# Input blocking for the grouped convolution moved from TensorE transposes to ScalarE reorders plus SBUF-to-SBUF DMAs, with the startup and first-tile schedule rearranged

A Trainium2 kernel in raw Bass, reviewed for correctness before it was run.

## The reference

~~~python
import numpy as np
import jax
import jax.numpy as jnp
def _softmax(x, axis=-1):
    return jax.nn.softmax(x, axis=axis)
def _gelu(x):
    return jax.nn.gelu(x, approximate=True)
def _silu(x):
    return jax.nn.silu(x)
def _sigmoid(x):
    return jax.nn.sigmoid(x)
def _layernorm(x, axis=-1, eps=1e-05):
    m = jnp.mean(x, axis=axis, keepdims=True)
    v = jnp.var(x, axis=axis, keepdims=True)
    return (x - m) / jnp.sqrt(v + eps)
def _scatter_add(tgt, idx, src, axis=0):
    return tgt.at[idx].add(src)
def _segment_sum(src, seg, n):
    return jax.ops.segment_sum(src, seg, n)
kernel_name = 'mk_adaln_ffn_d1_seqx_r4_00b0e8'
def setup_inputs(seed: int=0):
    np.random.seed(seed)
    _w = jnp.asarray
    def _rec_inputs():
        import jax
        import jax.numpy as jnp
        _rk = jax.random.key(seed)
        x = -0.000125 + 0.9999 * jax.random.normal(jax.random.fold_in(_rk, 1), (32, 64, 1024), jnp.float32)
        _lenS = 64 - jax.random.randint(jax.random.fold_in(_rk, 7), (32,), 0, max(1, 64 // 4) + 1, jnp.int32)
        _lenS2 = 64 - jax.random.randint(jax.random.fold_in(_rk, 8), (32,), 0, max(1, 64 // 4) + 1, jnp.int32)
        cond_128 = 0.0061147 + 1.02565 * jax.random.normal(jax.random.fold_in(_rk, 11), (32, 128), jnp.float32)
        fside_S_0 = -0.022604 + 0.987366 * jax.random.normal(jax.random.fold_in(_rk, 12), (64,), jnp.float32)
        return (x, cond_128, fside_S_0)
    x, cond_128, fside_S_0 = _rec_inputs()
    def _L0_cond_setup():
        import jax, jax.numpy as jnp
        import numpy as np
        from jax import lax
        N, C_IN, L = (32, 64, 1024)
        C_OUT, K, GROUPS = (64, 9, 4)
        C_DIM, PAD, STRIDE = (128, 4, 1)
        key = jax.random.key(seed)
        k1, k2, k3, k4, k5 = jax.random.split(key, 5)
        x = jax.random.normal(k1, (N, C_IN, L), dtype=jnp.float32)
        c = jax.random.normal(k2, (N, C_DIM), dtype=jnp.float32)
        weight = jax.random.normal(k3, (C_OUT, C_IN // GROUPS, K), dtype=jnp.float32)
        c_weight = jax.random.normal(k4, (C_OUT, C_DIM), dtype=jnp.float32)
        bias = jax.random.normal(k5, (C_OUT,), dtype=jnp.float32)
        return {'x': x, 'c': c, 'weight': weight, 'c_weight': c_weight, 'bias': bias}
    _L0_cond_all = _L0_cond_setup()
    _L0_cond_in = {k: v for k, v in _L0_cond_all.items() if k in ('weight', 'c_weight')}
    del _L0_cond_all
    def _L0_ffn_setup():
        import jax, jax.numpy as jnp
        import numpy as np
        SCALE = 16.0 / 8.0
        key = jax.random.key(seed)
        ks = jax.random.split(key, 6)
        B, S, IN, OUT, E, R = (4, 512, 1024, 1024, 4, 8)
        x = jax.random.normal(ks[0], (B, S, IN), dtype=jnp.float32)
        W = jax.random.normal(ks[1], (OUT, IN), dtype=jnp.float32) * 0.02
        b = jax.random.normal(ks[2], (OUT,), dtype=jnp.float32) * 0.02
        A = jax.random.normal(ks[3], (E, R, IN), dtype=jnp.float32) * 0.02
        Bm = jax.random.normal(ks[4], (E, OUT, R), dtype=jnp.float32) * 0.02
        Wr = jax.random.normal(ks[5], (E, IN), dtype=jnp.float32) * 0.02
        return {'x': x, 'W': W, 'b': b, 'A': A, 'Bm': Bm, 'Wr': Wr}
    _L0_ffn_all = _L0_ffn_setup()
    _L0_ffn_in = {k: v for k, v in _L0_ffn_all.items() if k in ('W', 'b', 'A', 'Bm', 'Wr')}
    del _L0_ffn_all
    return {'x': x, 'cond_128': cond_128, 'fside_S_0': fside_S_0, 'L0_cond_weight': _L0_cond_in['weight'], 'L0_cond_c_weight': _L0_cond_in['c_weight'], 'L0_ffn_W': _L0_ffn_in['W'], 'L0_ffn_b': _L0_ffn_in['b'], 'L0_ffn_A': _L0_ffn_in['A'], 'L0_ffn_Bm': _L0_ffn_in['Bm'], 'L0_ffn_Wr': _L0_ffn_in['Wr']}
def reference(x, cond_128, fside_S_0, L0_cond_weight, L0_cond_c_weight, L0_ffn_W, L0_ffn_b, L0_ffn_A, L0_ffn_Bm, L0_ffn_Wr):
    import jax
    import jax.numpy as jnp
    def _L0_cond_ref(x, c, weight, c_weight, bias):
        import jax, jax.numpy as jnp
        import numpy as np
        from jax import lax
        N, C_IN, L = (32, 64, 1024)
        C_OUT, K, GROUPS = (64, 9, 4)
        C_DIM, PAD, STRIDE = (128, 4, 1)
        out = lax.conv_general_dilated(x, weight, window_strides=(STRIDE,), padding=[(PAD, PAD)], dimension_numbers=('NCH', 'OIH', 'NCH'), feature_group_count=GROUPS)
        ctx = jnp.einsum('nd,od->no', c, c_weight)
        out = out + ctx[:, :, None] + bias[None, :, None]
        return out
    def _L0_ffn_ref(x, W, b, A, Bm, Wr):
        import jax, jax.numpy as jnp
        import numpy as np
        SCALE = 16.0 / 8.0
        base_out = jnp.einsum('bsi,oi->bso', x, W) + b
        gates = jax.nn.softmax(jnp.einsum('bsi,ei->bse', x, Wr), axis=-1)
        proj_r = jnp.einsum('bsi,eri->bser', x, A)
        lora_out = jnp.einsum('bser,eor->bseo', proj_r, Bm)
        lora_mix = jnp.einsum('bse,bseo->bso', gates * SCALE, lora_out)
        return base_out + lora_mix
    x = x + _L0_ffn_ref(_L0_cond_ref(x, cond_128, L0_cond_weight, L0_cond_c_weight, fside_S_0), L0_ffn_W, L0_ffn_b, L0_ffn_A, L0_ffn_Bm, L0_ffn_Wr)
    return x
_drawn_inputs = setup_inputs
def setup_inputs(seed=0):
    import zlib
    import numpy as np
    out = dict(_drawn_inputs(seed))
    spreads = {}
    factors = {'L0_ffn_b': 30.598}
    for name, (base, spread) in spreads.items():
        noise = np.random.default_rng([zlib.crc32(name.encode()), seed]).standard_normal(out[name].shape)
        drawn = base * np.exp(spread * noise) if base else spread * noise
        out[name] = jnp.asarray(drawn.astype(out[name].dtype))
    for name, factor in factors.items():
        out[name] = (out[name] * factor).astype(out[name].dtype)
    return out
~~~

## The kernel before

This version passed the check below.

~~~python
from contextlib import ExitStack
import concourse.bass as bass
from concourse import mybir
F32 = mybir.dt.float32
F32R = mybir.dt.float32r
ALU = mybir.AluOpType
ACT = mybir.ActivationFunctionType
AX_X = mybir.AxisListType.X
P = 128
BANK = 512
UNROLL = 2
LORA_SCALE = 2.0
def adaln_ffn(nc, x, cond, bias, conv_w, c_weight, W, b, A, Bm, Wr, out):
    N, C, L = x.shape
    C_OUT, CI, K = conv_w.shape
    COND = cond.shape[1]
    M = W.shape[0]
    EXPERTS, RANK = A.shape[0], A.shape[1]
    G = C // CI
    O = C_OUT // G
    R = L // P
    HALF = R // 2
    PAIR = P // C
    TILES = N // PAIR
    ER = EXPERTS * RANK
    HEAD = EXPERTS + ER
    COLS = HEAD + M
    MT = M // P
    SPLIT = 354
    BOUNDS = [0, SPLIT, 2 * SPLIT, COLS]
    NB = len(BOUNDS) - 1
    GN = PAIR * G
    RB = BANK // P
    assert C == C_OUT and K == 2 * HALF + 1 and R * CI == P and R * O == P and PAIR == 2
    assert G * P == BANK and R == 2 * RB and COLS - 2 * SPLIT <= BANK and TILES % UNROLL == 0
    LAST = TILES - UNROLL
    G_HI, G_HI2, G_LO, ONES = 0, ER, 2 * ER, 3 * ER
    x_rows = x.rearrange("n c l -> (n c) l")
    out_rows = out.rearrange("n c l -> (n c) l")
    with ExitStack() as ctx:
        def sb(name, shape, dt=F32):
            return ctx.enter_context(nc.sbuf_tensor(name, shape, dt))
        def sem(name):
            return ctx.enter_context(nc.semaphore(name))
        x_sb = sb("x_sb", [P, 2, L])
        y_sb = sb("y_sb", [P, 2, M])
        xt = sb("xt", [P, GN, R, CI])
        xp = sb("xp", [P, GN, P + 1])
        h32 = sb("h32", [P, R, P])
        h_hi = sb("h_hi", [P, 2, R, P], F32R)
        h_lo = sb("h_lo", [P, 2, R, P], F32R)
        w_hi = sb("w_hi", [P, R, COLS], F32R)
        w_lo = sb("w_lo", [P, R, COLS], F32R)
        w_nat = sb("w_nat", [P, MT, L])
        head_nat = sb("head_nat", [HEAD, L])
        toep = sb("toep", [P, 2, G, R, O])
        band = sb("band", [C_OUT, R, 2 * R, CI])
        conv_nat = sb("conv_nat", [C_OUT, CI * K])
        cond_nat = sb("cond_nat", [N, COND])
        cw_nat = sb("cw_nat", [C_OUT, COND])
        cond_t = sb("cond_t", [COND, N + C_OUT])
        bias_sb = sb("bias_sb", [N, C_OUT])
        shift = sb("shift", [N, C_OUT])
        shift_diag = sb("shift_diag", [N, N, C_OUT])
        shift_all = sb("shift_all", [P, N * C_OUT])
        ident = sb("ident", [P, P])
        ones = sb("ones", [N, P])
        bm_nat = sb("bm_nat", [P, MT, EXPERTS, RANK])
        b_nat = sb("b_nat", [P, MT])
        up_nat = sb("up_nat", [P, MT, P])
        up = sb("up", [P, M], F32R)
        gate = sb("gate", [P, 8])
        gates = sb("gates", [P, EXPERTS])
        mixed = sb("mixed", [P, ER])
        mix_parts = sb("mix_parts", [P, P])
        mix_t = sb("mix_t", [P, P], F32R)
        ps = ctx.enter_context(nc.psum_tensor("ps", [P, 8, BANK], F32))
        SETUP_BANKS = [NB, NB + 1, NB + 2]
        PREP = 2 * NB
        x_loaded = [sem(f"x_loaded{i}") for i in range(2)]
        x_copied = sem("x_copied")
        y_stored = [sem(f"y_stored{i}") for i in range(2)]
        w_loaded = [sem(f"w_loaded{i}") for i in range(MT)]
        conv_loaded = sem("conv_loaded")
        cond_loaded = sem("cond_loaded")
        head_loaded = sem("head_loaded")
        up_loaded = sem("up_loaded")
        ident_ready = sem("ident_ready")
        pool_step = sem("pool_step")
        band_ready = sem("band_ready")
        edges_ready = sem("edges_ready")
        fill_step = sem("fill_step")
        up_parts = sem("up_parts")
        setup_done = sem("setup_done")
        act_took = sem("act_took")
        dve_took = sem("dve_took")
        w_hi_ready = sem("w_hi_ready")
        diag_ready = sem("diag_ready")
        turned = sem("turned")
        xt_ready = sem("xt_ready")
        blocked = sem("blocked")
        xp_ready = sem("xp_ready")
        conv_done = sem("conv_done")
        h_ready = sem("h_ready")
        h_hi_ready = sem("h_hi_ready")
        h_lo_ready = sem("h_lo_ready")
        head_done = sem("head_done")
        max_ready = sem("max_ready")
        exp_ready = sem("exp_ready")
        gate_step = sem("gate_step")
        mix_ready = sem("mix_ready")
        mix_turned = sem("mix_turned")
        mix_t_ready = sem("mix_t_ready")
        y_done = sem("y_done")
        y_ready = sem("y_ready")
        GATE_STEPS = 5
        SETUP = [("toep", 0), ("toep", 1), ("cond", 0), ("ctx", 0)]
        SETUP += [("shift", i) for i in range(N * C_OUT // BANK)]
        SETUP += [("head", 0)]
        SETUP += [("w", (mt, half)) for mt in range(MT) for half in range(2)]
        SETUP += [("up", 0), ("up", 1)]
        BY_ACT = ("toep", "cond", "shift", "up")
        def place(kind, index):
            return SETUP.index((kind, index))
        def setup_bank(k):
            return ps[:, SETUP_BANKS[k % 3], :]
        def taken(eng, k):
            mine = SETUP[k][0] in BY_ACT
            n = sum((kind in BY_ACT) == mine for kind, _ in SETUP[:k + 1])
            eng.wait_ge(act_took if mine else dve_took, n)
        def uses(t, buf, ago=0):
            return (t - buf - ago) * 8 + 16
        W_NEED = [0] + [-(-(BOUNDS[i + 1] - HEAD) // P) for i in range(NB)]
        def w_groups(i):
            return range(place("w", (W_NEED[i], 0)), place("w", (W_NEED[i + 1] - 1, 1)) + 1)
        block = ctx.enter_context(nc.Block())
        @block.sync
        def _(sp):
            def load_x(u, row):
                sp.dma_start(x_sb[:, u, :], x_rows[bass.ds(row, P), :]).then_inc(x_loaded[u], 16)
            sp.dma_start(conv_nat[:], conv_w.rearrange("o c k -> o (c k)")).then_inc(conv_loaded, 16)
            load_x(0, 0)
            for mt in range(MT):
                sp.dma_start(w_nat[:, mt, :], W[mt * P:(mt + 1) * P, :]).then_inc(w_loaded[mt], 16)
            load_x(1, P)
            def store(buf, row):
                sp.dma_start(out_rows[bass.ds(row, P), :], y_sb[:, buf, :]).then_inc(y_stored[buf], 16)
            def slot(t, u):
                sp.wait_ge(x_copied, t + 1)
                load_x(u, (t + 2) * P)
                sp.wait_ge(y_ready, t + 1)
                store(u, t * P)
            with sp.Fori(0, LAST // UNROLL) as pair:
                for u in range(UNROLL):
                    slot(pair * UNROLL + u, u)
            for u in range(UNROLL):
                sp.wait_ge(y_ready, LAST + u + 1)
                store(u, (LAST + u) * P)
            for buf in range(2):
                sp.wait_ge(y_stored[buf], 16 * TILES // 2)
        @block.gpsimd
        def _(pool):
            nc.gpsimd.memset(ident[:], 0.0).then_inc(pool_step, 1)
            pool.wait_ge(pool_step, 1)
            nc.gpsimd.affine_select(out=ident[:], in_=ident[:], compare_op=ALU.not_equal, fill=1.0,
                                    base=0, pattern=[[-1, P]], channel_multiplier=1).then_inc(ident_ready, 1)
            nc.gpsimd.memset(band[:], 0.0).then_inc(pool_step, 1)
            pool.wait_ge(pool_step, 2)
            pool.wait_ge(conv_loaded, 16)
            for r in range(R):
                last = nc.gpsimd.tensor_copy(band[:, r, r:r + K, :],
                                             conv_nat[:].rearrange("p (c k) -> p k c", k=K))
                last.then_inc(band_ready, 1)
        @block.tensor
        def _(pe):
            def turn(out_ap, in_ap):
                n = in_ap.shape[0]
                return pe.transpose(out_ap, in_ap, ident[0:n, 0:n])
            def turn_x(u, half):
                bank = ps[:, PREP + half, :]
                src = x_sb[:, u, :].rearrange("p (j r) -> p r j", r=R)
                for i in range(RB):
                    last = turn(bank[:, i * P:(i + 1) * P], src[:, half * RB + i, :])
                last.then_inc(turned, 1)
            def block_x(s):
                for g in range(G):
                    last = turn(ps[:, PREP + s, g * P:(g + 1) * P],
                                xt[:, s * G + g, :, :].rearrange("p r c -> p (r c)"))
                last.then_inc(blocked, 1)
            def convolve(s):
                for g in range(G):
                    for i in range(2):
                        last = pe.matmul(ps[:, PREP + s, g * P:(g + 1) * P], xp[:, s * G + g, i:i + P],
                                         toep[:, i, g, :, :].rearrange("p r o -> p (r o)"),
                                         start=(i == 0), stop=(i == 1))
                last.then_inc(conv_done, 1)
            def product(buf, i, rs):
                a, z = BOUNDS[i], BOUNDS[i + 1]
                acc = ps[:, NB * buf + i, 0:z - a]
                for r in rs:
                    for lhs, rhs in ((h_hi, w_hi), (h_hi, w_lo), (h_lo, w_hi)):
                        last = pe.matmul(acc, lhs[:, buf, r, :], rhs[:, r, a:z],
                                         start=(r == 0 and lhs is h_hi and rhs is w_hi),
                                         stop=(r == R - 1 and lhs is h_lo))
                if rs[-1] == R - 1 and i == 0:
                    last.then_inc(head_done, 1)
            def lora_up(buf, t):
                pe.wait_ge(mix_t_ready, t + 1)
                for i in range(NB):
                    a = max(BOUNDS[i], HEAD)
                    z = BOUNDS[i + 1]
                    pe.matmul(ps[:, NB * buf + i, a - BOUNDS[i]:z - BOUNDS[i]], mix_t[:], up[:, a - HEAD:z - HEAD],
                              start=False, stop=True, skip_group_check=True).then_inc(y_done, 1)
            def setup(k):
                kind, index = SETUP[k]
                bank = setup_bank(k)
                if k >= 3:
                    taken(pe, k - 3)
                if kind == "toep":
                    pe.wait_ge(band_ready, R)
                    for r in range(R):
                        src = band[:, r, index * R:(index + 1) * R, :].rearrange("p l c -> p (l c)")
                        last = turn(bank[:, r * C_OUT:(r + 1) * C_OUT], src)
                elif kind == "cond":
                    pe.wait_ge(cond_loaded, 48)
                    turn(bank[:, 0:N], cond_nat[:])
                    last = turn(bank[:, N:N + C_OUT], cw_nat[:])
                elif kind == "ctx":
                    taken(pe, place("cond", 0))
                    last = pe.matmul(bank[0:N, 0:C_OUT], cond_t[:, 0:N], cond_t[:, N:N + C_OUT],
                                     start=True, stop=True)
                elif kind == "shift":
                    if index == 0:
                        pe.wait_ge(diag_ready, 1)
                        pe.wait_ge(edges_ready, 3)
                    n = BANK // C_OUT
                    last = pe.matmul(bank, ones[:], shift_diag[:, index * n:(index + 1) * n, :]
                                     .rearrange("p n o -> p (n o)"), start=True, stop=True)
                elif kind == "head":
                    pe.wait_ge(head_loaded, 32)
                    src = head_nat[:].rearrange("p (j r) -> p r j", r=R)
                    for r in range(R):
                        last = turn(bank[:, r * HEAD:(r + 1) * HEAD], src[:, r, :])
                elif kind == "w":
                    mt, half = index
                    if half == 0:
                        pe.wait_ge(w_loaded[mt], 16)
                    src = w_nat[:, mt, :].rearrange("p (j r) -> p r j", r=R)
                    for i in range(RB):
                        last = turn(bank[:, i * P:(i + 1) * P], src[:, half * RB + i, :])
                elif kind == "up":
                    if index == 0:
                        pe.wait_ge(up_parts, 5)
                    for i in range(MT // 2):
                        last = turn(bank[:, i * P:(i + 1) * P], up_nat[:, index * MT // 2 + i, :])
                last.then_inc(setup_done, 1)
            pe.wait_ge(ident_ready, 1)
            pe.wait_ge(x_loaded[0], 16)
            turn_x(0, 0)
            turn_x(0, 1)
            setup(place("toep", 0))
            setup(place("toep", 1))
            setup(place("cond", 0))
            pe.wait_ge(xt_ready, 2)
            block_x(0)
            block_x(1)
            setup(place("ctx", 0))
            taken(pe, place("toep", 1))
            pe.wait_ge(edges_ready, 2)
            for s in range(2):
                pe.wait_ge(xp_ready, s + 1)
                convolve(s)
            for k in range(place("shift", 0), place("w", (0, 0))):
                setup(k)
            def tile(t, u, first=False, last=False):
                buf, nxt = u, 1 - u
                for i in range(NB):
                    for rs in ((0, 1), (2, 3), (4, 5), (6, 7)):
                        step = (i, rs[0])
                        if first and rs[0] == 0:
                            for k in w_groups(i):
                                setup(k)
                            taken(pe, w_groups(i)[-1])
                        if step == (0, 0):
                            pe.wait_ge(h_lo_ready, t + 1)
                        product(buf, i, rs)
                        if first and step == (2, 4):
                            setup(place("up", 0))
                            setup(place("up", 1))
                        if step == (2, 4):
                            pe.wait_ge(h_ready, 2 * t + 2)
                            pe.wait_ge(mix_ready, t + 1)
                            if not last:
                                pe.wait_ge(h_ready, 2 * t + 4)
                            turn(ps[:, PREP, 0:P], mix_parts[:]).then_inc(mix_turned, 1)
                        if last:
                            continue
                        if step == (0, 0):
                            pe.wait_ge(x_loaded[nxt], uses(t + 1, nxt))
                            if not first:
                                pe.wait_ge(mix_t_ready, t)
                            turn_x(nxt, 0)
                        if step == (0, 2):
                            pe.wait_ge(h_ready, 2 * t + 2)
                            turn_x(nxt, 1)
                        if step == (0, 6):
                            pe.wait_ge(xt_ready, 2 * t + 4)
                            block_x(0)
                            block_x(1)
                        if step == (1, 2):
                            pe.wait_ge(xp_ready, 2 * t + 3)
                            convolve(0)
                        if step == (1, 6):
                            pe.wait_ge(xp_ready, 2 * t + 4)
                            convolve(1)
                if first:
                    taken(pe, place("up", 1))
                lora_up(buf, t)
            tile(0, 0, first=True)
            tile(1, 1)
            with pe.Fori(1, LAST // UNROLL) as pair:
                for u in range(UNROLL):
                    tile(pair * UNROLL + u, u)
            for u in range(UNROLL):
                tile(LAST + u, u, last=(u == UNROLL - 1))
        @block.scalar
        def _(act):
            act.dma_start(cond_nat[:], cond).then_inc(cond_loaded, 16)
            act.dma_start(cw_nat[:], c_weight).then_inc(cond_loaded, 16)
            act.dma_start(bias_sb[:], bias.rearrange("(a o) -> a o", a=1).broadcast_to([N, C_OUT])).then_inc(cond_loaded, 16)
            act.dma_start(head_nat[0:EXPERTS, :], Wr).then_inc(head_loaded, 16)
            act.dma_start(head_nat[EXPERTS:HEAD, :], A.rearrange("e r l -> (e r) l")).then_inc(head_loaded, 16)
            for e in range(EXPERTS):
                act.dma_start(bm_nat[:, :, e, :], Bm[e].rearrange("(m p) r -> p m r", p=P)).then_inc(up_loaded, 16)
            act.dma_start(b_nat[:], b.rearrange("(m p) -> p m", p=P), allow_slow_non_contiguous=True).then_inc(up_loaded, 16)
            def take_blocks(s, n):
                act.wait_ge(blocked, n)
                src = ps[:, PREP + s, :].rearrange("p (g j) -> p g j", g=G)
                nc.scalar.copy(xp[0:P // 2, s * G:(s + 1) * G, 1:P + 1], src[0:P // 2])
                nc.scalar.copy(xp[P // 2:P, s * G:(s + 1) * G, 0:P], src[P // 2:P]).then_inc(xp_ready, 1)
            def copy_x(t, u):
                act.wait_ge(x_loaded[u], uses(t, u))
                if not isinstance(t, int) or t >= 2:
                    act.wait_ge(y_stored[u], uses(t, u, 2))
                nc.scalar.copy(y_sb[:, u, :], x_sb[:, u, :]).then_inc(x_copied, 1)
            def round_h(buf, t):
                act.wait_ge(h_ready, 2 * t + 2)
                nc.scalar.copy(h_hi[:, buf, :, :], h32[:]).then_inc(h_hi_ready, 1)
            def setup(k):
                kind, index = SETUP[k]
                bank = setup_bank(k)
                act.wait_ge(setup_done, k + 1)
                if kind == "toep":
                    nc.scalar.copy(toep[:, index, :, :, :].rearrange("p g r o -> p r g o"),
                                   bank.rearrange("p (r g o) -> p r g o", r=R, g=G)).then_inc(act_took, 1)
                elif kind == "cond":
                    nc.scalar.copy(cond_t[:], bank[:, 0:N + C_OUT]).then_inc(act_took, 1)
                elif kind == "shift":
                    nc.scalar.copy(shift_all[:, index * BANK:(index + 1) * BANK], bank).then_inc(act_took, 1)
                elif kind == "head":
                    nc.scalar.copy(w_hi[:, :, 0:HEAD],
                                   bank[:, 0:R * HEAD].rearrange("p (r c) -> p r c", r=R)).then_inc(w_hi_ready, 1)
                elif kind == "w":
                    mt, half = index
                    a = HEAD + mt * P
                    nc.scalar.copy(w_hi[:, half * RB:(half + 1) * RB, a:a + P],
                                   bank.rearrange("p (r c) -> p r c", r=RB)).then_inc(w_hi_ready, 1)
                elif kind == "up":
                    nc.scalar.copy(up[:, index * BANK:(index + 1) * BANK], bank).then_inc(act_took, 1)
            setup(place("toep", 0))
            setup(place("toep", 1))
            setup(place("cond", 0))
            take_blocks(0, 1)
            take_blocks(1, 2)
            copy_x(0, 0)
            for k in range(place("shift", 0), place("w", (0, 0))):
                setup(k)
            round_h(0, 0)
            for k in w_groups(0):
                setup(k)
            def tile(t, u, first=False, last=False):
                buf = u
                if not last:
                    take_blocks(0, 2 * t + 3)
                    take_blocks(1, 2 * t + 4)
                if first:
                    for k in w_groups(1):
                        setup(k)
                act.wait_ge(max_ready, t + 1)
                nc.scalar.activation(gate[:, 4:4 + EXPERTS], ps[:, NB * buf, 0:EXPERTS], ACT.Exp,
                                     bias=gate[:, 0:1], accum_out=gate[:, 1:2]).then_inc(exp_ready, 1)
                if not last:
                    round_h(1 - buf, t + 1)
                    copy_x(t + 1, 1 - buf)
                if first:
                    for k in w_groups(2):
                        setup(k)
                    setup(place("up", 0))
                    setup(place("up", 1))
                act.wait_ge(mix_turned, t + 1)
                nc.scalar.copy(mix_t[:], ps[:, PREP, 0:P]).then_inc(mix_t_ready, 1)
            tile(0, 0, first=True)
            tile(1, 1)
            with act.Fori(1, LAST // UNROLL) as pair:
                for u in range(UNROLL):
                    tile(pair * UNROLL + u, u)
            for u in range(UNROLL):
                tile(LAST + u, u, last=(u == UNROLL - 1))
        @block.vector
        def _(dve):
            def take_x(half, n):
                dve.wait_ge(turned, n)
                slot = (half * RB + HALF) % R
                nc.vector.tensor_copy(xt[:, :, slot:slot + RB, :].rearrange("p n r c -> p r n c"),
                                      ps[:, PREP + half, :].rearrange("p (r n c) -> p r n c", r=RB, n=GN)
                                      ).then_inc(xt_ready, 1)
            def take_conv(s, n, t):
                dve.wait_ge(conv_done, n)
                if isinstance(t, int):
                    add = shift_all[:, (t * PAIR + s) * C_OUT:(t * PAIR + s + 1) * C_OUT]
                else:
                    add = shift_all[:, bass.ds(t * (PAIR * C_OUT) + s * C_OUT, C_OUT)]
                add = add.rearrange("p (r g o) -> p r g o", r=1, g=G).broadcast_to([P, R, G, O])
                nc.vector.tensor_tensor(h32[:, :, s * C_OUT:(s + 1) * C_OUT].rearrange("p r (g o) -> p r g o", g=G),
                                        ps[:, PREP + s, :].rearrange("p (g r o) -> p r g o", g=G, r=R),
                                        add, ALU.add).then_inc(h_ready, 1)
            def split_h(buf, t):
                dve.wait_ge(h_hi_ready, t + 1)
                nc.vector.tensor_tensor(h_lo[:, buf, :, :], h32[:], h_hi[:, buf, :, :].bitcast(F32),
                                        ALU.subtract).then_inc(h_lo_ready, 1)
            def setup(k):
                kind, index = SETUP[k]
                bank = setup_bank(k)
                if kind == "ctx":
                    dve.wait_ge(setup_done, k + 1)
                    nc.vector.tensor_tensor(shift[:], bank[0:N, 0:C_OUT], bias_sb[:], ALU.add).then_inc(dve_took, 1)
                    dve.wait_ge(dve_took, 1)
                    dve.wait_ge(ident_ready, 1)
                    nc.vector.tensor_tensor(
                        shift_diag[:],
                        shift[:].rearrange("p (n o) -> p n o", n=1).broadcast_to([N, N, C_OUT]),
                        ident[0:N, 0:N].rearrange("p (n o) -> p n o", o=1).broadcast_to([N, N, C_OUT]),
                        ALU.mult).then_inc(diag_ready, 1)
                elif kind == "head":
                    dve.wait_ge(w_hi_ready, 1)
                    nc.vector.tensor_tensor(w_lo[:, :, 0:HEAD], bank[:, 0:R * HEAD].rearrange("p (r c) -> p r c", r=R),
                                            w_hi[:, :, 0:HEAD].bitcast(F32), ALU.subtract).then_inc(dve_took, 1)
                elif kind == "w":
                    mt, half = index
                    a = HEAD + mt * P
                    dve.wait_ge(w_hi_ready, 2 + 2 * mt + half)
                    rs = slice(half * RB, (half + 1) * RB)
                    nc.vector.tensor_tensor(w_lo[:, rs, a:a + P], bank.rearrange("p (r c) -> p r c", r=RB),
                                            w_hi[:, rs, a:a + P].bitcast(F32), ALU.subtract).then_inc(dve_took, 1)
            def up_columns():
                bm = bm_nat[:].rearrange("p m e r -> p m (e r)")
                bb = b_nat[:].rearrange("p (m a) -> p m a", a=1)
                dve.wait_ge(up_loaded, 16 * (EXPERTS + 1))
                dve.wait_ge(fill_step, 3)
                nc.vector.tensor_copy(up_nat[:, :, G_HI:G_HI + ER].bitcast(F32R), bm).then_inc(up_parts, 1)
                nc.vector.tensor_copy(up_nat[:, :, G_LO:G_LO + ER].bitcast(F32R), bm).then_inc(up_parts, 1)
                nc.vector.tensor_copy(up_nat[:, :, ONES:ONES + 1].bitcast(F32R), bb).then_inc(up_parts, 1)
                dve.wait_ge(up_parts, 3)
                nc.vector.tensor_tensor(up_nat[:, :, G_HI2:G_HI2 + ER], bm, up_nat[:, :, G_HI:G_HI + ER],
                                        ALU.subtract).then_inc(up_parts, 1)
                nc.vector.tensor_tensor(up_nat[:, :, ONES + 1:ONES + 2], bb, up_nat[:, :, ONES:ONES + 1],
                                        ALU.subtract).then_inc(up_parts, 1)
            nc.vector.memset(xp[0:P // 2, :, 0:1], 0.0).then_inc(edges_ready, 1)
            nc.vector.memset(xp[P // 2:P, :, P:P + 1], 0.0).then_inc(edges_ready, 1)
            nc.vector.memset(ones[:], 1.0).then_inc(edges_ready, 1)
            nc.vector.memset(mix_parts[:, ONES:P], 0.0).then_inc(fill_step, 1)
            nc.vector.memset(up_nat[:, :, ONES:P], 0.0).then_inc(fill_step, 1)
            dve.wait_ge(fill_step, 1)
            nc.vector.memset(mix_parts[:, ONES:ONES + 2], 1.0).then_inc(fill_step, 1)
            take_x(0, 1)
            take_x(1, 2)
            setup(place("ctx", 0))
            dve.wait_ge(act_took, 3 + N * C_OUT // BANK)
            take_conv(0, 1, 0)
            take_conv(1, 2, 0)
            setup(place("head", 0))
            split_h(0, 0)
            for k in w_groups(0):
                setup(k)
            def gating(buf, t):
                logits = ps[:, NB * buf, 0:EXPERTS]
                down = ps[:, NB * buf, EXPERTS:HEAD].rearrange("p (e r) -> p e r", e=EXPERTS)
                base = t * GATE_STEPS
                dve.wait_ge(head_done, t + 1)
                nc.vector.tensor_reduce(gate[:, 0:1], logits, AX_X, ALU.max, negate=True).then_inc(max_ready, 1)
                dve.wait_ge(exp_ready, t + 1)
                nc.vector.reciprocal(gate[:, 2:3], gate[:, 1:2]).then_inc(gate_step, 1)
                dve.wait_ge(gate_step, base + 1)
                nc.vector.tensor_scalar(gates[:], gate[:, 4:4 + EXPERTS], gate[:, 2:3], LORA_SCALE,
                                        ALU.mult, ALU.mult).then_inc(gate_step, 1)
                dve.wait_ge(gate_step, base + 2)
                nc.vector.tensor_tensor(mixed[:].rearrange("p (e r) -> p e r", e=EXPERTS), down,
                                        gates[:].rearrange("p (e r) -> p e r", r=1)
                                        .broadcast_to([P, EXPERTS, RANK]), ALU.mult).then_inc(gate_step, 1)
                dve.wait_ge(gate_step, base + 3)
                nc.vector.tensor_copy(mix_parts[:, G_HI:G_HI + ER].bitcast(F32R), mixed[:]).then_inc(gate_step, 1)
                nc.vector.tensor_copy(mix_parts[:, G_HI2:G_HI2 + ER].bitcast(F32R), mixed[:]).then_inc(gate_step, 1)
                dve.wait_ge(gate_step, base + 5)
                nc.vector.tensor_tensor(mix_parts[:, G_LO:G_LO + ER], mixed[:], mix_parts[:, G_HI:G_HI + ER],
                                        ALU.subtract).then_inc(mix_ready, 1)
            def finish(t, u):
                buf = u
                dve.wait_ge(x_copied, t + 1)
                for i in range(NB):
                    a, z = max(BOUNDS[i], HEAD), BOUNDS[i + 1]
                    dve.wait_ge(y_done, NB * t + i + 1)
                    last = nc.vector.tensor_tensor(y_sb[:, buf, a - HEAD:z - HEAD],
                                                   ps[:, NB * buf + i, a - BOUNDS[i]:z - BOUNDS[i]],
                                                   y_sb[:, buf, a - HEAD:z - HEAD], ALU.add)
                last.then_inc(y_ready, 1)
            def tile(t, u, first=False, last=False):
                buf = u
                if not last:
                    take_x(0, 2 * t + 3)
                    take_x(1, 2 * t + 4)
                if first:
                    for k in w_groups(1):
                        setup(k)
                if not last:
                    take_conv(0, 2 * t + 3, t + 1)
                gating(buf, t)
                if not last:
                    take_conv(1, 2 * t + 4, t + 1)
                    split_h(1 - buf, t + 1)
                if first:
                    for k in w_groups(2):
                        setup(k)
                    up_columns()
                finish(t, u)
            tile(0, 0, first=True)
            tile(1, 1)
            with dve.Fori(1, LAST // UNROLL) as pair:
                for u in range(UNROLL):
                    tile(pair * UNROLL + u, u)
            for u in range(UNROLL):
                tile(LAST + u, u, last=(u == UNROLL - 1))
_INS = ['x', 'cond_128', 'fside_S_0', 'L0_cond_weight', 'L0_cond_c_weight', 'L0_ffn_W', 'L0_ffn_b',
        'L0_ffn_A', 'L0_ffn_Bm', 'L0_ffn_Wr']
_OUTS = [((32, 64, 1024), 'float32')]
def kernel(**inputs):
    import numpy as _np
    import concourse.bacc as _bacc
    from concourse import mybir as _mybir
    from concourse.bass_utils import run_bass_kernel_spmd as _run
    nc = _bacc.Bacc("TRN2", target_bir_lowering=False, num_devices=1)
    arrays, args = {}, []
    for name in _INS:
        a = _np.ascontiguousarray(inputs[name])
        arrays[f"in_{name}_dram"] = a
        args.append(nc.dram_tensor(f"in_{name}_dram", a.shape, _mybir.dt.from_np(a.dtype), kind="ExternalInput").ap())
    for i, (shape, dtype) in enumerate(_OUTS):
        dt = _mybir.dt.from_np(_np.dtype(dtype))
        args.append(nc.dram_tensor(f"out_{i}_dram", shape, dt, kind="ExternalOutput").ap())
    adaln_ffn(nc, *args)
    r = _run(nc, [arrays], core_ids=[0])
    got = tuple(r.results[0][f"out_{i}_dram"] for i in range(len(_OUTS)))
    return got[0]
~~~

## The change

The change takes the two rounds of per-tile x transposes off TensorE. ScalarE writes x into a padded, phase-major buffer `xr`, and eight DMAs per tile spread each 16-channel group over 128 partitions of `xp`. The Toeplitz weights move to the matching (channel, phase) row order and are built on VectorE. The first tile also turns the next weight group between products, so that weight preparation overlaps with the main matmuls.

~~~diff
--- before.py
+++ after.py
@@ -43,9 +43,9 @@
         def sem(name):
             return ctx.enter_context(nc.semaphore(name))
         x_sb = sb("x_sb", [P, 2, L])
         y_sb = sb("y_sb", [P, 2, M])
-        xt = sb("xt", [P, GN, R, CI])
+        xr = sb("xr", [P, R, P + 1])
         xp = sb("xp", [P, GN, P + 1])
         h32 = sb("h32", [P, R, P])
         h_hi = sb("h_hi", [P, 2, R, P], F32R)
         h_lo = sb("h_lo", [P, 2, R, P], F32R)
@@ -53,9 +53,9 @@
         w_lo = sb("w_lo", [P, R, COLS], F32R)
         w_nat = sb("w_nat", [P, MT, L])
         head_nat = sb("head_nat", [HEAD, L])
         toep = sb("toep", [P, 2, G, R, O])
-        band = sb("band", [C_OUT, R, 2 * R, CI])
+        band = sb("band", [C_OUT, R, 2, CI, R])
         conv_nat = sb("conv_nat", [C_OUT, CI * K])
         cond_nat = sb("cond_nat", [N, COND])
         cw_nat = sb("cw_nat", [C_OUT, COND])
         cond_t = sb("cond_t", [COND, N + C_OUT])
@@ -95,12 +95,10 @@
         act_took = sem("act_took")
         dve_took = sem("dve_took")
         w_hi_ready = sem("w_hi_ready")
         diag_ready = sem("diag_ready")
-        turned = sem("turned")
-        xt_ready = sem("xt_ready")
-        blocked = sem("blocked")
-        xp_ready = sem("xp_ready")
+        xr_ready = sem("xr_ready")
+        xp_loaded = sem("xp_loaded")
         conv_done = sem("conv_done")
         h_ready = sem("h_ready")
         h_hi_ready = sem("h_hi_ready")
         h_lo_ready = sem("h_lo_ready")
@@ -133,22 +131,28 @@
         W_NEED = [0] + [-(-(BOUNDS[i + 1] - HEAD) // P) for i in range(NB)]
         def w_groups(i):
             return range(place("w", (W_NEED[i], 0)), place("w", (W_NEED[i + 1] - 1, 1)) + 1)
         block = ctx.enter_context(nc.Block())
+        def move_x(eng):
+            for i in range(GN):
+                eng.dma_start(xp[:, i, :], xr[i * CI:(i + 1) * CI, :, :]).then_inc(xp_loaded, 16)
         @block.sync
         def _(sp):
             def load_x(u, row):
                 sp.dma_start(x_sb[:, u, :], x_rows[bass.ds(row, P), :]).then_inc(x_loaded[u], 16)
-            sp.dma_start(conv_nat[:], conv_w.rearrange("o c k -> o (c k)")).then_inc(conv_loaded, 16)
             load_x(0, 0)
             for mt in range(MT):
                 sp.dma_start(w_nat[:, mt, :], W[mt * P:(mt + 1) * P, :]).then_inc(w_loaded[mt], 16)
-            load_x(1, P)
+                if mt == 2:
+                    load_x(1, P)
             def store(buf, row):
                 sp.dma_start(out_rows[bass.ds(row, P), :], y_sb[:, buf, :]).then_inc(y_stored[buf], 16)
             def slot(t, u):
                 sp.wait_ge(x_copied, t + 1)
                 load_x(u, (t + 2) * P)
+                sp.wait_ge(conv_done, 2 * t + 4)
+                sp.wait_ge(xr_ready, t + 3)
+                move_x(sp)
                 sp.wait_ge(y_ready, t + 1)
                 store(u, t * P)
             with sp.Fori(0, LAST // UNROLL) as pair:
                 for u in range(UNROLL):
@@ -163,31 +167,13 @@
             nc.gpsimd.memset(ident[:], 0.0).then_inc(pool_step, 1)
             pool.wait_ge(pool_step, 1)
             nc.gpsimd.affine_select(out=ident[:], in_=ident[:], compare_op=ALU.not_equal, fill=1.0,
                                     base=0, pattern=[[-1, P]], channel_multiplier=1).then_inc(ident_ready, 1)
-            nc.gpsimd.memset(band[:], 0.0).then_inc(pool_step, 1)
-            pool.wait_ge(pool_step, 2)
-            pool.wait_ge(conv_loaded, 16)
-            for r in range(R):
-                last = nc.gpsimd.tensor_copy(band[:, r, r:r + K, :],
-                                             conv_nat[:].rearrange("p (c k) -> p k c", k=K))
-                last.then_inc(band_ready, 1)
         @block.tensor
         def _(pe):
             def turn(out_ap, in_ap):
                 n = in_ap.shape[0]
                 return pe.transpose(out_ap, in_ap, ident[0:n, 0:n])
-            def turn_x(u, half):
-                bank = ps[:, PREP + half, :]
-                src = x_sb[:, u, :].rearrange("p (j r) -> p r j", r=R)
-                for i in range(RB):
-                    last = turn(bank[:, i * P:(i + 1) * P], src[:, half * RB + i, :])
-                last.then_inc(turned, 1)
-            def block_x(s):
-                for g in range(G):
-                    last = turn(ps[:, PREP + s, g * P:(g + 1) * P],
-                                xt[:, s * G + g, :, :].rearrange("p r c -> p (r c)"))
-                last.then_inc(blocked, 1)
             def convolve(s):
                 for g in range(G):
                     for i in range(2):
                         last = pe.matmul(ps[:, PREP + s, g * P:(g + 1) * P], xp[:, s * G + g, i:i + P],
@@ -216,12 +202,12 @@
                 bank = setup_bank(k)
                 if k >= 3:
                     taken(pe, k - 3)
                 if kind == "toep":
-                    pe.wait_ge(band_ready, R)
+                    pe.wait_ge(band_ready, 2 * R)
                     for r in range(R):
-                        src = band[:, r, index * R:(index + 1) * R, :].rearrange("p l c -> p (l c)")
-                        last = turn(bank[:, r * C_OUT:(r + 1) * C_OUT], src)
+                        last = turn(bank[:, r * C_OUT:(r + 1) * C_OUT],
+                                    band[:, r, index, :, :].rearrange("p c l -> p (c l)"))
                 elif kind == "cond":
                     pe.wait_ge(cond_loaded, 48)
                     turn(bank[:, 0:N], cond_nat[:])
                     last = turn(bank[:, N:N + C_OUT], cw_nat[:])
@@ -254,66 +240,42 @@
                     for i in range(MT // 2):
                         last = turn(bank[:, i * P:(i + 1) * P], up_nat[:, index * MT // 2 + i, :])
                 last.then_inc(setup_done, 1)
             pe.wait_ge(ident_ready, 1)
-            pe.wait_ge(x_loaded[0], 16)
-            turn_x(0, 0)
-            turn_x(0, 1)
-            setup(place("toep", 0))
-            setup(place("toep", 1))
-            setup(place("cond", 0))
-            pe.wait_ge(xt_ready, 2)
-            block_x(0)
-            block_x(1)
-            setup(place("ctx", 0))
-            taken(pe, place("toep", 1))
-            pe.wait_ge(edges_ready, 2)
-            for s in range(2):
-                pe.wait_ge(xp_ready, s + 1)
+            for k in range(place("w", (0, 0))):
+                setup(k)
+            pe.wait_ge(xp_loaded, 16 * GN)
+            for s in range(PAIR):
                 convolve(s)
-            for k in range(place("shift", 0), place("w", (0, 0))):
+            for k in w_groups(0):
                 setup(k)
             def tile(t, u, first=False, last=False):
-                buf, nxt = u, 1 - u
+                buf = u
                 for i in range(NB):
-                    for rs in ((0, 1), (2, 3), (4, 5), (6, 7)):
-                        step = (i, rs[0])
-                        if first and rs[0] == 0:
-                            for k in w_groups(i):
-                                setup(k)
-                            taken(pe, w_groups(i)[-1])
-                        if step == (0, 0):
-                            pe.wait_ge(h_lo_ready, t + 1)
-                        product(buf, i, rs)
-                        if first and step == (2, 4):
+                    ahead = list(w_groups(i + 1)) if first and i + 1 < NB else []
+                    if first:
+                        taken(pe, w_groups(i)[-1])
+                    if i == 0:
+                        pe.wait_ge(h_lo_ready, t + 1)
+                    for r in range(R):
+                        product(buf, i, (r,))
+                        if ahead:
+                            setup(ahead.pop(0))
+                        if first and (i, r) == (2, 3):
                             setup(place("up", 0))
                             setup(place("up", 1))
-                        if step == (2, 4):
-                            pe.wait_ge(h_ready, 2 * t + 2)
-                            pe.wait_ge(mix_ready, t + 1)
-                            if not last:
-                                pe.wait_ge(h_ready, 2 * t + 4)
-                            turn(ps[:, PREP, 0:P], mix_parts[:]).then_inc(mix_turned, 1)
-                        if last:
-                            continue
-                        if step == (0, 0):
-                            pe.wait_ge(x_loaded[nxt], uses(t + 1, nxt))
+                        if (i, r) == (1, 0) and not last:
+                            pe.wait_ge(xp_loaded, 16 * GN * (t + 2))
                             if not first:
                                 pe.wait_ge(mix_t_ready, t)
-                            turn_x(nxt, 0)
-                        if step == (0, 2):
-                            pe.wait_ge(h_ready, 2 * t + 2)
-                            turn_x(nxt, 1)
-                        if step == (0, 6):
-                            pe.wait_ge(xt_ready, 2 * t + 4)
-                            block_x(0)
-                            block_x(1)
-                        if step == (1, 2):
-                            pe.wait_ge(xp_ready, 2 * t + 3)
                             convolve(0)
-                        if step == (1, 6):
-                            pe.wait_ge(xp_ready, 2 * t + 4)
+                        if (i, r) == (1, 4) and not last:
                             convolve(1)
+                        if (i, r) == (2, 5):
+                            if not last:
+                                pe.wait_ge(h_ready, 2 * t + 3)
+                            pe.wait_ge(mix_ready, t + 1)
+                            turn(ps[:, PREP, 0:P], mix_parts[:]).then_inc(mix_turned, 1)
                 if first:
                     taken(pe, place("up", 1))
                 lora_up(buf, t)
             tile(0, 0, first=True)
@@ -324,23 +286,20 @@
             for u in range(UNROLL):
                 tile(LAST + u, u, last=(u == UNROLL - 1))
         @block.scalar
         def _(act):
+            act.dma_start(conv_nat[:], conv_w.rearrange("o c k -> o (c k)")).then_inc(conv_loaded, 16)
             act.dma_start(cond_nat[:], cond).then_inc(cond_loaded, 16)
             act.dma_start(cw_nat[:], c_weight).then_inc(cond_loaded, 16)
             act.dma_start(bias_sb[:], bias.rearrange("(a o) -> a o", a=1).broadcast_to([N, C_OUT])).then_inc(cond_loaded, 16)
-            act.dma_start(head_nat[0:EXPERTS, :], Wr).then_inc(head_loaded, 16)
-            act.dma_start(head_nat[EXPERTS:HEAD, :], A.rearrange("e r l -> (e r) l")).then_inc(head_loaded, 16)
-            for e in range(EXPERTS):
-                act.dma_start(bm_nat[:, :, e, :], Bm[e].rearrange("(m p) r -> p m r", p=P)).then_inc(up_loaded, 16)
-            act.dma_start(b_nat[:], b.rearrange("(m p) -> p m", p=P), allow_slow_non_contiguous=True).then_inc(up_loaded, 16)
-            def take_blocks(s, n):
-                act.wait_ge(blocked, n)
-                src = ps[:, PREP + s, :].rearrange("p (g j) -> p g j", g=G)
-                nc.scalar.copy(xp[0:P // 2, s * G:(s + 1) * G, 1:P + 1], src[0:P // 2])
-                nc.scalar.copy(xp[P // 2:P, s * G:(s + 1) * G, 0:P], src[P // 2:P]).then_inc(xp_ready, 1)
+            def reorder_x(t, u):
+                act.wait_ge(x_loaded[u], uses(t, u))
+                if not isinstance(t, int) or t > 0:
+                    act.wait_ge(xp_loaded, 16 * GN * t)
+                src = x_sb[:, u, :].rearrange("p (b r) -> p r b", r=R)
+                nc.scalar.copy(xr[:, 0:HALF, 1:P + 1], src[:, HALF:R, :])
+                nc.scalar.copy(xr[:, HALF:R, 0:P], src[:, 0:HALF, :]).then_inc(xr_ready, 1)
             def copy_x(t, u):
-                act.wait_ge(x_loaded[u], uses(t, u))
                 if not isinstance(t, int) or t >= 2:
                     act.wait_ge(y_stored[u], uses(t, u, 2))
                 nc.scalar.copy(y_sb[:, u, :], x_sb[:, u, :]).then_inc(x_copied, 1)
             def round_h(buf, t):
@@ -366,24 +325,30 @@
                     nc.scalar.copy(w_hi[:, half * RB:(half + 1) * RB, a:a + P],
                                    bank.rearrange("p (r c) -> p r c", r=RB)).then_inc(w_hi_ready, 1)
                 elif kind == "up":
                     nc.scalar.copy(up[:, index * BANK:(index + 1) * BANK], bank).then_inc(act_took, 1)
-            setup(place("toep", 0))
-            setup(place("toep", 1))
-            setup(place("cond", 0))
-            take_blocks(0, 1)
-            take_blocks(1, 2)
+            reorder_x(0, 0)
+            act.wait_ge(edges_ready, 2)
+            act.wait_ge(xr_ready, 1)
+            move_x(act)
+            act.dma_start(head_nat[0:EXPERTS, :], Wr).then_inc(head_loaded, 16)
+            act.dma_start(head_nat[EXPERTS:HEAD, :], A.rearrange("e r l -> (e r) l")).then_inc(head_loaded, 16)
+            for e in range(EXPERTS):
+                act.dma_start(bm_nat[:, :, e, :], Bm[e].rearrange("(m p) r -> p m r", p=P)).then_inc(up_loaded, 16)
+            act.dma_start(b_nat[:], b.rearrange("(m p) -> p m", p=P), allow_slow_non_contiguous=True).then_inc(up_loaded, 16)
+            for k in range(place("w", (0, 0))):
+                if SETUP[k][0] != "ctx":
+                    setup(k)
             copy_x(0, 0)
-            for k in range(place("shift", 0), place("w", (0, 0))):
-                setup(k)
             round_h(0, 0)
             for k in w_groups(0):
                 setup(k)
-            def tile(t, u, first=False, last=False):
+            reorder_x(1, 1)
+            act.wait_ge(conv_done, 2)
+            act.wait_ge(xr_ready, 2)
+            move_x(act)
+            def tile(t, u, first=False, last=False, ahead=True):
                 buf = u
-                if not last:
-                    take_blocks(0, 2 * t + 3)
-                    take_blocks(1, 2 * t + 4)
                 if first:
                     for k in w_groups(1):
                         setup(k)
                 act.wait_ge(max_ready, t + 1)
@@ -391,8 +356,10 @@
                                      bias=gate[:, 0:1], accum_out=gate[:, 1:2]).then_inc(exp_ready, 1)
                 if not last:
                     round_h(1 - buf, t + 1)
                     copy_x(t + 1, 1 - buf)
+                if ahead:
+                    reorder_x(t + 2, buf)
                 if first:
                     for k in w_groups(2):
                         setup(k)
                     setup(place("up", 0))
@@ -404,17 +371,11 @@
             with act.Fori(1, LAST // UNROLL) as pair:
                 for u in range(UNROLL):
                     tile(pair * UNROLL + u, u)
             for u in range(UNROLL):
-                tile(LAST + u, u, last=(u == UNROLL - 1))
+                tile(LAST + u, u, last=(u == UNROLL - 1), ahead=False)
         @block.vector
         def _(dve):
-            def take_x(half, n):
-                dve.wait_ge(turned, n)
-                slot = (half * RB + HALF) % R
-                nc.vector.tensor_copy(xt[:, :, slot:slot + RB, :].rearrange("p n r c -> p r n c"),
-                                      ps[:, PREP + half, :].rearrange("p (r n c) -> p r n c", r=RB, n=GN)
-                                      ).then_inc(xt_ready, 1)
             def take_conv(s, n, t):
                 dve.wait_ge(conv_done, n)
                 if isinstance(t, int):
                     add = shift_all[:, (t * PAIR + s) * C_OUT:(t * PAIR + s + 1) * C_OUT]
@@ -455,26 +416,30 @@
             def up_columns():
                 bm = bm_nat[:].rearrange("p m e r -> p m (e r)")
                 bb = b_nat[:].rearrange("p (m a) -> p m a", a=1)
                 dve.wait_ge(up_loaded, 16 * (EXPERTS + 1))
-                dve.wait_ge(fill_step, 3)
+                dve.wait_ge(fill_step, 4)
                 nc.vector.tensor_copy(up_nat[:, :, G_HI:G_HI + ER].bitcast(F32R), bm).then_inc(up_parts, 1)
                 nc.vector.tensor_copy(up_nat[:, :, G_LO:G_LO + ER].bitcast(F32R), bm).then_inc(up_parts, 1)
                 nc.vector.tensor_copy(up_nat[:, :, ONES:ONES + 1].bitcast(F32R), bb).then_inc(up_parts, 1)
                 dve.wait_ge(up_parts, 3)
                 nc.vector.tensor_tensor(up_nat[:, :, G_HI2:G_HI2 + ER], bm, up_nat[:, :, G_HI:G_HI + ER],
                                         ALU.subtract).then_inc(up_parts, 1)
                 nc.vector.tensor_tensor(up_nat[:, :, ONES + 1:ONES + 2], bb, up_nat[:, :, ONES:ONES + 1],
                                         ALU.subtract).then_inc(up_parts, 1)
-            nc.vector.memset(xp[0:P // 2, :, 0:1], 0.0).then_inc(edges_ready, 1)
-            nc.vector.memset(xp[P // 2:P, :, P:P + 1], 0.0).then_inc(edges_ready, 1)
+            nc.vector.memset(xr[:, 0:HALF, 0:1], 0.0).then_inc(edges_ready, 1)
+            nc.vector.memset(xr[:, HALF:R, P:P + 1], 0.0).then_inc(edges_ready, 1)
             nc.vector.memset(ones[:], 1.0).then_inc(edges_ready, 1)
             nc.vector.memset(mix_parts[:, ONES:P], 0.0).then_inc(fill_step, 1)
+            nc.vector.memset(band[:], 0.0).then_inc(fill_step, 1)
+            dve.wait_ge(fill_step, 2)
+            nc.vector.memset(mix_parts[:, ONES:ONES + 2], 1.0).then_inc(fill_step, 1)
+            taps = conv_nat[:].rearrange("p (c k) -> p c k", k=K)
+            dve.wait_ge(conv_loaded, 16)
+            for r in range(R):
+                nc.vector.tensor_copy(band[:, r, 0, :, r:R], taps[:, :, 0:R - r]).then_inc(band_ready, 1)
+                nc.vector.tensor_copy(band[:, r, 1, :, 0:r + 1], taps[:, :, R - r:K]).then_inc(band_ready, 1)
             nc.vector.memset(up_nat[:, :, ONES:P], 0.0).then_inc(fill_step, 1)
-            dve.wait_ge(fill_step, 1)
-            nc.vector.memset(mix_parts[:, ONES:ONES + 2], 1.0).then_inc(fill_step, 1)
-            take_x(0, 1)
-            take_x(1, 2)
             setup(place("ctx", 0))
             dve.wait_ge(act_took, 3 + N * C_OUT // BANK)
             take_conv(0, 1, 0)
             take_conv(1, 2, 0)
@@ -514,11 +479,8 @@
                                                    y_sb[:, buf, a - HEAD:z - HEAD], ALU.add)
                 last.then_inc(y_ready, 1)
             def tile(t, u, first=False, last=False):
                 buf = u
-                if not last:
-                    take_x(0, 2 * t + 3)
-                    take_x(1, 2 * t + 4)
                 if first:
                     for k in w_groups(1):
                         setup(k)
                 if not last:
~~~

## The check

The check is the build for the chip, then a run in the instruction-level simulator with its race detector on. The run must end, and the outputs must be finite and agree with the reference within bounds. The ways it can end:

A. it passes
B. a data race: two accesses to the same memory (SBUF, PSUM or DRAM) that nothing orders, a PSUM bank conflict among them
C. a semaphore race: a wait that different increments can meet, or an increment or clear that is not ordered with a wait and can change what the wait sees
D. deadlock or hang: instructions wait on each other for ever, whether the build finds the cycle, the simulator stops, or the run times out
E. NaN or inf turns up in an output or on the way
F. wrong values: finite, but they differ from the reference by more than the check allows
G. a read of memory that was never written or still holds another tile's data, or an access out of bounds
H. the build refuses the kernel: no space, an operand or instruction that the hardware rules do not allow, or a check of the builder such as low-precision accumulation
I. the chip stops the program with an error

## The review, before the run

**Layout.** With padded position m = l + 4 = 8b' + r', `reorder_x` puts x at `xr[:, r', b']`. For r' < 4 it reads phase r' + 4 of block b' − 1, and for r' ≥ 4 it reads phase r' − 4 of block b'. The edges left over are column 0 of the low phases and column P of the high ones, which are the two that are memset. `move_x` maps (c, r) to partition 8c + r. `band` is turned as `p c l -> p (c l)`, so the rows agree. Taps: half 0 has k = l − r and half 1 has k = 8 + l' − r, giving r + 1 entries from R − r to 8. Correct.

**DMA shapes.** `xp[:, i, :]` is [128, 129] and its source is [16, 8, 129]. Element counts and order match, and each side's partition is dim 0 only, as the Trainium skill's "DMA: Bandwidth & Descriptors" page requires. The remaining doubt is whether the builder accepts unequal shapes.

**xr and xp reuse.** `reorder_x(t)` waits `xp_loaded` ≥ 128t, so every earlier move has landed. Moves wait for `conv_done` (2 on ScalarE, 2t + 4 on SP) and for `xr_ready`. The convolution waits for 128(t + 2). The next move cannot start before that convolution, so no partial counts mix. Safe.

**Edges.** The VectorE memsets of `xr` and the first ScalarE reorder are unordered but touch disjoint elements. ScalarE waits `edges_ready` ≥ 2 before the first move, and SP inherits that order through `xr_ready`. Safe if the detector works on exact bytes.

**x_sb and y_sb.** `copy_x` dropped its load wait, but `reorder_x` of the same tile ran earlier on ScalarE. SP reloads only after `x_copied`. Safe.

**Weight columns.** `W_NEED` is [0, 3, 6, 8]. Product 0 reads columns 0–353 while group 1 writes 420–803. Product 1 reads 354–707 while group 2 writes 804–1059. Disjoint.

**VectorE setup counts.** `fill_step` waits of 2 and 4 and a `band_ready` wait of 16 match their increments.

**Startup order.** PE runs setup 0–8, the convolutions and w 9–14. ScalarE's head copy, VectorE's `take_conv`, `round_h` and `split_h` each find their producer earlier in the other stream. No cycle there.

**First tile, least trusted.** SETUP indices are toep 0–1, cond 2, ctx 3, shift 4–7, head 8, w 9–24, up 25–26. Hence `w_groups(1)` is 15–20 and `w_groups(2)` is 21–24. Only three setup banks exist, so `setup(k)` does `taken(pe, k - 3)`.

In column block i = 1, PE runs `setup(ahead.pop(0))` after each r:
- r = 0: setup 21 waits for 18 to be taken, then `convolve(0)` runs and `conv_done` becomes 3.
- r = 1 and r = 2: setups 22 and 23 wait for 19 and 20, which VectorE takes in `w_groups(1)`.
- r = 3: setup 24 waits for 21 to be taken. That needs `dve_took` ≥ 15: ctx, head and w 9–21.
- r = 4: `convolve(1)` would bring `conv_done` to 4.

VectorE's tile 0 takes `w_groups(1)`, which leaves `dve_took` at 14. It then runs `take_conv(0, 3, 1)`, `gating`, and `take_conv(1, 2 * t + 4, t + 1)`, which waits `conv_done` ≥ 4. Only after that and `split_h` does it reach `w_groups(2)`, whose first entry gives count 15.

So PE at r = 3 waits for VectorE's 15th take, and VectorE waits for the convolution PE issues at r = 4. ScalarE does not break the cycle. Its `round_h(1 - buf, t + 1)` waits `h_ready` ≥ 4, which needs the same `take_conv(1, …)`, and its `w_groups(2)` copies come later still. PE issues in order, so nothing after the wait can run.

In the earlier version group 2 was turned at the start of i = 2, after both convolutions, so this edge did not exist. Running four group-2 setups ahead with three banks is one too many before `convolve(1)`.

Everything before this point has its producers in place, so only a builder refusal or an over-cautious race report could come first.

A 2%, B 4%, C 1%, D 86%, E 0.5%, F 1%, G 0.5%, H 4%, I 1%.

Forecast: D

## The result

The version deadlocked.

~~~text
DeadlockException: Deadlock detected!
simulate(): machine quiescent with 50 timeline(s) still parked — deadlock:
  core 0 I-1000: parked on SemWait { wait: SyncWait { sync_type: semaphore, id: 131, ant_name: Some("h_ready"), wait_mode: sem_ge_imm, wait_value: Some(4), wait_reg: None }, receive_overhead_ns: 8 }
  core 0 I-1001: parked on DeviceAcquire { device: Engine { engine: Activation, component: WAIT_STAGE }, role: OTHER, parts: DeviceParts { mask: 65535, mode: 0 } }
  core 0 I-1003: parked on DeviceAcquire { device: Engine { engine: Activation, component: WAIT_STAGE }, role: OTHER, parts: DeviceParts { mask: 65535, mode: 0 } }
  core 0 I-1190: parked on SemWait { wait: SyncWait { sync_type: semaphore, id: 130, ant_name: Some("conv_done"), wait_mode: sem_ge_imm, wait_value: Some(4), wait_reg: None }, receive_overhead_ns: 7 }
  core 0 I-1192: parked on DeviceAcquire { device: Engine { engine: DVE, component: WAIT_STAGE }, role: OTHER, parts: DeviceParts { mask: 65535, mode: 0 } }
  core 0 I-1194: parked on DeviceAcquire { device: Engine { engine: DVE, component: WAIT_STAGE }, role: OTHER, parts: DeviceParts { mask: 65535, mode: 0 } }
  core 0 I-1196: parked on DeviceAcquire { device: Engine { engine: DVE, component: WAIT_STAGE }, role: OTHER, parts: DeviceParts { mask: 65535, mode: 0 } }
  core 0 I-1198: parked on DeviceAcquire { device: Engine { engine: DVE, component: WAIT_STAGE }, role: OTHER, parts: DeviceParts { mask: 65535, mode: 0 } }
  core 0 I-1200: parked on DeviceAcquire { device: Engine { engine: DVE, component: WAIT_STAGE }, role: OTHER, parts: DeviceParts { mask: 65535, mode: 0 } }
  core 0 I-1202: parked on DeviceAcquire { device: Engine { engine: DVE, component: WAIT_STAGE }, role: OTHER, parts: DeviceParts { mask: 65535, mode: 0 } }
  core 0 I-1441: parked on SemWait { wait: SyncWait { sync_type: semaphore, id: 96, ant_name: Some("barrier_Pool_Activation_PE_DVE_SP_gather"), wait_mode: sem_ge_imm, wait_value: Some(4), wait_reg: None }, receive_overhead_ns: 8 }
  core 0 I-348: parked on DeviceAcquire { device: Engine { engine: PE, component: WAIT_STAGE }, role: OTHER, parts: DeviceParts { mask: 65535, mode: 0 } }
  core 0 I-348: parked on SemWait { wait: SyncWait { sync_type: semaphore, id: 125, ant_name: Some("dve_took"), wait_mode: sem_ge_imm, wait_value: Some(15), wait_reg: None }, receive_overhead_ns: 29 }
  core 0 I-349: parked on DeviceAcquire { device: Engine { engine: PE, component: WAIT_STAGE }, role: OTHER, parts: DeviceParts { mask: 65535, mode: 0 } }
[cut]
~~~

## The repair

A later version passed the same check. Against the failing version:

~~~diff
--- before.py
+++ after.py
@@ -149,7 +149,6 @@
             def slot(t, u):
                 sp.wait_ge(x_copied, t + 1)
                 load_x(u, (t + 2) * P)
-                sp.wait_ge(conv_done, 2 * t + 4)
                 sp.wait_ge(xr_ready, t + 3)
                 move_x(sp)
                 sp.wait_ge(y_ready, t + 1)
@@ -268,7 +267,7 @@
                             if not first:
                                 pe.wait_ge(mix_t_ready, t)
                             convolve(0)
-                        if (i, r) == (1, 4) and not last:
+                        if (i, r) == (1, 2) and not last:
                             convolve(1)
                         if (i, r) == (2, 5):
                             if not last:
~~~

## Which parts matter

Each of these was run through the same check:

- only the part of the repair at lines 152 to 152 (from `sp.wait_ge(conv_done, 2 * t + 4)`) of the failing version: deadlocked, as before
- only the part of the repair at lines 271 to 271 (from `if (i, r) == (1, 4) and not last:`) of the failing version: passed the check

## Why

**The lines.** In PE's `tile(0, 0, first=True)`, each step r runs `product(buf, i, (r,))`, then `if ahead: setup(ahead.pop(0))`, and only then tests for a convolution. The second convolution sat behind `if (i, r) == (1, 4) and not last:`.

**PE, the holder of the convolution.** SETUP numbers are ctx 3, head 8, w 9–24. For i = 1, `ahead` is `w_groups(2)`, that is 21 to 24. With three setup banks, `setup(k)` runs `taken(pe, k - 3)`.
- r = 0: setup 21 waits for 18 (`dve_took` ≥ 12). `convolve(0)` then brings `conv_done` to 3.
- r = 1: setup 22 waits for 19 (≥ 13).
- r = 2: setup 23 waits for 20 (≥ 14).
- r = 3: setup 24 waits for 21. ctx, head and w 9–21 make 1 + 1 + 13 = 15.
- r = 4: `convolve(1)`, which would bring `conv_done` to 4.

The wait for 15 stands before `convolve(1)` in PE's code.

**VectorE, the holder of take 15.** Its tile 0 runs `w_groups(1)` (15–20), which ends at `dve_took` = 14. Then come `take_conv(0, 2 * t + 3, t + 1)`, `gating(buf, t)`, `take_conv(1, 2 * t + 4, t + 1)` and `split_h(1 - buf, t + 1)`. Only after these does `w_groups(2)` give count 15. The wait for `conv_done` ≥ 4 inside the second `take_conv` stands before take 15.

So PE waits for VectorE's count of 15, and VectorE waits for PE's count of 4. Each release lies behind the other's wait. The tool prints both: `dve_took` with `wait_value: Some(15)` and `conv_done` with `wait_value: Some(4)`.

ScalarE is held by the cycle. `round_h(1 - buf, t + 1)` waits for `h_ready` at 2·1 + 2 = 4, while `take_conv(0, …)` has only brought it to 3. This is the `h_ready` line of the message. Its copies for `w_groups(2)` come later, so it cannot release VectorE either.

**The repair.** Line 271, which now tests `(1, 2)`, is the cure, and it passed alone. At r = 2, setup 23 needs only count 14, which VectorE has already given. `convolve(1)` follows, issued before setup 24, so `conv_done` can reach 4 whether or not setup 24's wait is met. `take_conv(1, …)`, `round_h`, `split_h` and take 21 can then run, and the wait for 15 is met. The cycle is broken, not hidden from the checker. By the code order, r = 3 would not have helped: setup 24 comes before the convolution test in that step (not run).

Dropping `sp.wait_ge(conv_done, 2 * t + 4)` has nothing to do with the fault; alone it deadlocked as before. By the code the wait was redundant. `sp.wait_ge(xr_ready, t + 3)` needs `reorder_x(t + 2, buf)`, which follows `round_h(1 - buf, t + 1)` on ScalarE. That waits for `h_ready` ≥ 2t + 4, and so for `conv_done` ≥ 2t + 4.

**Not settled.** The output is cut, and the `conv_done` line names no engine. SP's first slot also waits for 4 there. The instruction number, next to the parked DVE entries, points to VectorE.

## On a chip

It would hang on a chip too, because the two waits are unsatisfiable in program order whatever the timing. The Trainium skill's "Debugging Trainium Hangs" page lists an unsatisfiable set of semaphore waits among the causes of kernel hangs, and its "TensorE: Matmul & The Clock Gate" page says matmuls stay in program order, so `convolve(1)` cannot pass the stalled setup. No chip run is shown.

## The review in hindsight

The review was right in letter and in cause. The deciding step was to number SETUP, apply `taken(pe, k - 3)` to each entry of `ahead`, and set the result against VectorE's stream: "r = 3: setup 24 waits for 21 to be taken. That needs `dve_took` ≥ 15". It then placed VectorE's fifteenth take behind `take_conv(1, 2 * t + 4, t + 1)`. The tool printed the same 15 and 4, and also the `h_ready` ≥ 4 that the review gave for ScalarE.

Its sentence "Running four group-2 setups ahead with three banks is one too many before `convolve(1)`" names the place the repair changes. It accepted SP's `conv_done` wait as part of the ordering and did not note that `xr_ready` already implies it. That has no bearing on the outcome.

## What to carry to other kernels

When one-time setup work is interleaved into a steady-state loop to run ahead, list each engine's stream for that first trip in code order and write the semaphore value beside every wait. With B rotating buffers, entry k waits for entry k − B to be taken. Check that the consumer reaches that take before any wait on something the producer issues after entry k. Here the fourth group-2 entry over three banks closed the cycle, and moving the one convolution ahead of it was enough.
